# Edge-phase gate logits on the Vector engine as fused multiply-reduce, with the semaphores around it and the side one-hot staging re-counted

A Trainium2 kernel in raw Bass, reviewed for correctness before it was run.

## The reference

~~~python
import numpy as np
import jax
import jax.numpy as jnp
def _softmax(x, axis=-1):
    return jax.nn.softmax(x, axis=axis)
def _gelu(x):
    return jax.nn.gelu(x, approximate=True)
def _silu(x):
    return jax.nn.silu(x)
def _sigmoid(x):
    return jax.nn.sigmoid(x)
def _layernorm(x, axis=-1, eps=1e-05):
    m = jnp.mean(x, axis=axis, keepdims=True)
    v = jnp.var(x, axis=axis, keepdims=True)
    return (x - m) / jnp.sqrt(v + eps)
def _scatter_add(tgt, idx, src, axis=0):
    return tgt.at[idx].add(src)
def _segment_sum(src, seg, n):
    return jax.ops.segment_sum(src, seg, n)
kernel_name = 'mk_gnn_preln_d2_gnn_r8_d6ea26'
def setup_inputs(seed: int=0):
    np.random.seed(seed)
    _w = jnp.asarray
    def _rec_inputs():
        import jax
        import jax.numpy as jnp
        _gk = jax.random.key(seed)
        x = -0.0001006 + 1 * jax.random.normal(jax.random.fold_in(_gk, 1), (12500, 96), jnp.float32)
        src = jax.random.randint(jax.random.fold_in(_gk, 2), (400000,), 0, 12500, jnp.int32)
        dst = jax.random.randint(jax.random.fold_in(_gk, 3), (400000,), 0, 12500, jnp.int32)
        _o = jnp.argsort(dst, stable=True)
        src = src[_o]
        dst = dst[_o]
        edge_attr_32 = 0.000196303 + 1.00016 * jax.random.normal(jax.random.fold_in(_gk, 11), (400000, 32), jnp.float32)
        edge_weight = jax.random.uniform(jax.random.fold_in(_gk, 13), (400000,), jnp.float32, 0.0, 0.999998)
        return (x, src, dst, edge_attr_32, edge_weight)
    x, src, dst, edge_attr_32, edge_weight = _rec_inputs()
    def _L0_gnn_setup():
        import jax, jax.numpy as jnp
        import numpy as np
        N, E = (6250, 100000)
        ND, ED = (96, 32)
        def _gelu(x):
            return jax.nn.gelu(x, approximate=False)
        key = jax.random.key(seed)
        ks = jax.random.split(key, 16)
        s = lambda fan_in: 1.0 / np.sqrt(fan_in)
        inp = {'x': jax.random.normal(ks[0], (N, ND), jnp.float32), 'edge_index': jax.random.randint(ks[1], (2, E), 0, N, jnp.int32), 'edge_attr': jax.random.normal(ks[2], (E, ED), jnp.float32), 'mW1': jax.random.uniform(ks[3], (ND + ED, ND), jnp.float32, -s(ND + ED), s(ND + ED)), 'mb1': jnp.zeros((ND,), jnp.float32), 'mW2': jax.random.uniform(ks[4], (ND, ND), jnp.float32, -s(ND), s(ND)), 'mb2': jnp.zeros((ND,), jnp.float32), 'gW1': jax.random.uniform(ks[5], (ND + ED, ND), jnp.float32, -s(ND + ED), s(ND + ED)), 'gb1': jnp.zeros((ND,), jnp.float32), 'gW2': jax.random.uniform(ks[6], (ND, 1), jnp.float32, -s(ND), s(ND)), 'gb2': jnp.zeros((1,), jnp.float32), 'uW1': jax.random.uniform(ks[7], (2 * ND, ND), jnp.float32, -s(2 * ND), s(2 * ND)), 'ub1': jnp.zeros((ND,), jnp.float32), 'uW2': jax.random.uniform(ks[8], (ND, ND), jnp.float32, -s(ND), s(ND)), 'ub2': jnp.zeros((ND,), jnp.float32), 'ln_g': jnp.ones((ND,), jnp.float32), 'ln_b': jnp.zeros((ND,), jnp.float32)}
        return inp
    _L0_gnn_all = _L0_gnn_setup()
    _L0_gnn_in = {k: v for k, v in _L0_gnn_all.items() if k in ('mW1', 'mb1', 'mW2', 'mb2', 'gW1', 'gb1', 'gW2', 'gb2', 'uW1', 'ub1', 'uW2', 'ub2', 'ln_g', 'ln_b')}
    del _L0_gnn_all
    def _L1_gnn_setup():
        import jax, jax.numpy as jnp
        import numpy as np
        N = 6250
        E = 100000
        D = 96
        N_LAYER = 2
        def _gcn_conv(x, edge_index, edge_weight, W, b):
            n = x.shape[0]
            h = x @ W
            loop = jnp.arange(n, dtype=edge_index.dtype)
            row = jnp.concatenate([edge_index[0], loop])
            col = jnp.concatenate([edge_index[1], loop])
            w = jnp.concatenate([edge_weight, jnp.ones((n,), h.dtype)])
            deg = jax.ops.segment_sum(w, col, num_segments=n)
            deg_safe = jnp.where(deg > 0, deg, 1.0)
            dinv = jnp.where(deg > 0, jax.lax.rsqrt(deg_safe), 0.0)
            norm = dinv[row] * w * dinv[col]
            msg = norm[:, None] * h[row]
            out = jax.ops.segment_sum(msg, col, num_segments=n)
            return out + b
        key = jax.random.key(seed)
        ks = jax.random.split(key, 12)
        s = 1.0 / np.sqrt(D)
        x = jax.random.normal(ks[0], (N, D), jnp.float32)
        edge_index = jax.random.randint(ks[1], (2, E), 0, N, dtype=jnp.int64)
        edge_weight = jax.random.uniform(ks[2], (E,), jnp.float32)
        return {'x': x, 'edge_index': edge_index, 'edge_weight': edge_weight, 'W0': jax.random.normal(ks[3], (D, D), jnp.float32) * s, 'b0': jnp.zeros((D,), jnp.float32), 'W1': jax.random.normal(ks[4], (D, D), jnp.float32) * s, 'b1': jnp.zeros((D,), jnp.float32), 'Wr0': jax.random.normal(ks[5], (D, D), jnp.float32) * s, 'br0': jax.random.normal(ks[6], (D,), jnp.float32) * 0.01, 'Wr1': jax.random.normal(ks[7], (D, D), jnp.float32) * s, 'br1': jax.random.normal(ks[8], (D,), jnp.float32) * 0.01}
    _L1_gnn_all = _L1_gnn_setup()
    _L1_gnn_in = {k: v for k, v in _L1_gnn_all.items() if k in ('W0', 'b0', 'W1', 'b1', 'Wr0', 'br0', 'Wr1', 'br1')}
    del _L1_gnn_all
    return {'x': x, 'src': src, 'dst': dst, 'edge_attr_32': edge_attr_32, 'edge_weight': edge_weight, 'L0_gnn_mW1': _L0_gnn_in['mW1'], 'L0_gnn_mb1': _L0_gnn_in['mb1'], 'L0_gnn_mW2': _L0_gnn_in['mW2'], 'L0_gnn_mb2': _L0_gnn_in['mb2'], 'L0_gnn_gW1': _L0_gnn_in['gW1'], 'L0_gnn_gb1': _L0_gnn_in['gb1'], 'L0_gnn_gW2': _L0_gnn_in['gW2'], 'L0_gnn_gb2': _L0_gnn_in['gb2'], 'L0_gnn_uW1': _L0_gnn_in['uW1'], 'L0_gnn_ub1': _L0_gnn_in['ub1'], 'L0_gnn_uW2': _L0_gnn_in['uW2'], 'L0_gnn_ub2': _L0_gnn_in['ub2'], 'L0_gnn_ln_g': _L0_gnn_in['ln_g'], 'L0_gnn_ln_b': _L0_gnn_in['ln_b'], 'L1_gnn_W0': _L1_gnn_in['W0'], 'L1_gnn_b0': _L1_gnn_in['b0'], 'L1_gnn_W1': _L1_gnn_in['W1'], 'L1_gnn_b1': _L1_gnn_in['b1'], 'L1_gnn_Wr0': _L1_gnn_in['Wr0'], 'L1_gnn_br0': _L1_gnn_in['br0'], 'L1_gnn_Wr1': _L1_gnn_in['Wr1'], 'L1_gnn_br1': _L1_gnn_in['br1']}
def reference(x, src, dst, edge_attr_32, edge_weight, L0_gnn_mW1, L0_gnn_mb1, L0_gnn_mW2, L0_gnn_mb2, L0_gnn_gW1, L0_gnn_gb1, L0_gnn_gW2, L0_gnn_gb2, L0_gnn_uW1, L0_gnn_ub1, L0_gnn_uW2, L0_gnn_ub2, L0_gnn_ln_g, L0_gnn_ln_b, L1_gnn_W0, L1_gnn_b0, L1_gnn_W1, L1_gnn_b1, L1_gnn_Wr0, L1_gnn_br0, L1_gnn_Wr1, L1_gnn_br1):
    import jax
    import jax.numpy as jnp
    def _L0_gnn_ref(x, edge_index, edge_attr, mW1, mb1, mW2, mb2, gW1, gb1, gW2, gb2, uW1, ub1, uW2, ub2, ln_g, ln_b):
        import jax, jax.numpy as jnp
        import numpy as np
        N, E = (6250, 100000)
        ND, ED = (96, 32)
        def _gelu(x):
            return jax.nn.gelu(x, approximate=False)
        src, dst = (edge_index[0], edge_index[1])
        edge_input = jnp.concatenate([x[src], edge_attr], axis=-1)
        messages = _gelu(edge_input @ mW1 + mb1) @ mW2 + mb2
        gates = jax.nn.sigmoid(_gelu(edge_input @ gW1 + gb1) @ gW2 + gb2)
        aggregated = jax.ops.segment_sum(messages * gates, dst, num_segments=x.shape[0])
        combined = jnp.concatenate([x, aggregated], axis=-1)
        update = _gelu(combined @ uW1 + ub1) @ uW2 + ub2
        h = x + update
        mu = jnp.mean(h, axis=-1, keepdims=True)
        var = jnp.mean(jnp.square(h - mu), axis=-1, keepdims=True)
        return (h - mu) * jax.lax.rsqrt(var + 1e-05) * ln_g + ln_b
    def _L1_gnn_ref(x, edge_index, edge_weight, W0, b0, W1, b1, Wr0, br0, Wr1, br1):
        import jax, jax.numpy as jnp
        import numpy as np
        N = 6250
        E = 100000
        D = 96
        N_LAYER = 2
        def _gcn_conv(x, edge_index, edge_weight, W, b):
            n = x.shape[0]
            h = x @ W
            loop = jnp.arange(n, dtype=edge_index.dtype)
            row = jnp.concatenate([edge_index[0], loop])
            col = jnp.concatenate([edge_index[1], loop])
            w = jnp.concatenate([edge_weight, jnp.ones((n,), h.dtype)])
            deg = jax.ops.segment_sum(w, col, num_segments=n)
            deg_safe = jnp.where(deg > 0, deg, 1.0)
            dinv = jnp.where(deg > 0, jax.lax.rsqrt(deg_safe), 0.0)
            norm = dinv[row] * w * dinv[col]
            msg = norm[:, None] * h[row]
            out = jax.ops.segment_sum(msg, col, num_segments=n)
            return out + b
        layers = ((W0, b0, Wr0, br0), (W1, b1, Wr1, br1))
        for W, b, Wr, br in layers:
            h_in = x
            xc = _gcn_conv(x, edge_index, edge_weight, W, b)
            g = jax.nn.sigmoid(h_in @ Wr + br)
            x = jax.nn.relu((1.0 - g) * h_in + g * xc)
        return x
    edge_index = jnp.stack([src, dst])
    h = jnp.maximum(_layernorm(x, axis=-1), 0.0)
    x = x + _L0_gnn_ref(h, edge_index, edge_attr_32, L0_gnn_mW1, L0_gnn_mb1, L0_gnn_mW2, L0_gnn_mb2, L0_gnn_gW1, L0_gnn_gb1, L0_gnn_gW2, L0_gnn_gb2, L0_gnn_uW1, L0_gnn_ub1, L0_gnn_uW2, L0_gnn_ub2, L0_gnn_ln_g, L0_gnn_ln_b)
    h = jnp.maximum(_layernorm(x, axis=-1), 0.0)
    x = x + _L1_gnn_ref(h, edge_index, edge_weight, L1_gnn_W0, L1_gnn_b0, L1_gnn_W1, L1_gnn_b1, L1_gnn_Wr0, L1_gnn_br0, L1_gnn_Wr1, L1_gnn_br1)
    return x
_drawn_inputs = setup_inputs
def setup_inputs(seed=0):
    import zlib
    import numpy as np
    out = dict(_drawn_inputs(seed))
    spreads = {'L0_gnn_mb1': (0.0, 0.1),
     'L0_gnn_mb2': (0.0, 0.1),
     'L0_gnn_gb1': (0.0, 0.8),
     'L0_gnn_ub1': (0.0, 0.276),
     'L0_gnn_ub2': (0.0, 0.1),
     'L0_gnn_ln_g': (1.0, 0.2),
     'L0_gnn_ln_b': (0.0, 0.1),
     'L1_gnn_b0': (0.0, 0.722),
     'L1_gnn_b1': (0.0, 0.398)}
    factors = {'edge_weight': 30.599,
     'L0_gnn_gW1': 4.739,
     'L0_gnn_gW2': 8.0,
     'L1_gnn_br0': 64.0,
     'L1_gnn_br1': 64.0}
    for name, (base, spread) in spreads.items():
        noise = np.random.default_rng([zlib.crc32(name.encode()), seed]).standard_normal(out[name].shape)
        drawn = base * np.exp(spread * noise) if base else spread * noise
        out[name] = jnp.asarray(drawn.astype(out[name].dtype))
    for name, factor in factors.items():
        out[name] = (out[name] * factor).astype(out[name].dtype)
    return out
~~~

## The kernel before

This version passed the check below.

Parts that the change does not touch are left out, as marked.

~~~python
import contextlib
import concourse.bass as bass
import concourse.mybir as mybir
from concourse.alu_op_type import AluOpType as ALU
F32 = mybir.dt.float32
I32 = mybir.dt.int32
BF16 = mybir.dt.bfloat16
F16 = mybir.dt.float16
ACT = mybir.ActivationFunctionType
AX = mybir.AxisListType
N = 12500
E = 400000
D = 96
ED = 32
P = 128
EPS = 1e-5
TILES_PER_CHUNK = 7
CHUNK = P * TILES_PER_CHUNK
CHUNKS = -(-N // CHUNK)
NODES = CHUNKS * CHUNK
CF = TILES_PER_CHUNK * D
QUAD = 4
GROUP = 8
QUADS_PER_ITER = 4
GROUPS_PER_ITER = 2
TILES_PER_ITER = QUAD * QUADS_PER_ITER
ITERS = -(-E // (P * TILES_PER_ITER))
QUADS = ITERS * QUADS_PER_ITER
GROUPS = ITERS * GROUPS_PER_ITER
TILES = ITERS * TILES_PER_ITER
EDGES = TILES * P
WINDOW = 64
WINDOW_LOG2 = 6
ACC = NODES + WINDOW
GATE_ROW = D
DEG_ROW = D + 1
ACC_ROWS = D + 2
H2 = 2 * D
GB = GROUPS // 4
WEIGHT_LOADS = 17 + QUAD
SETUP_STEPS = 21
POOL_CONSTANTS = 12
COUNT_COPIES = 10
MIX_STEPS = 6
PAD_TILES = (EDGES - E) // P
PAD_GROUPS = -(-(EDGES - E) // (P * GROUP))
QUAD_SPARED = [min(QUAD - 1, max(0, PAD_TILES - QUAD * s)) for s in range(QUADS_PER_ITER)]
GROUP_SPARED = [min(GROUP - 1, max(0, PAD_TILES - GROUP * b)) for b in range(GROUPS_PER_ITER)]
HALF = CHUNK // 2
HALVES = 2 * CHUNKS
BLOCKS = CHUNKS * TILES_PER_CHUNK
FAN = 7
OCTET = 8
WIDTH = 20
UNIT_QUADS = 24
UNIT_OCTETS = UNIT_QUADS // 2
SIDE = QUAD * UNIT_QUADS
UNITS = 16
SIDE_TILES = SIDE * UNITS
SIDE_QUADS = SIDE_TILES // QUAD
OCTETS = SIDE_TILES // OCTET
MAIN_TILES = TILES - SIDE_TILES
STEP_SIZE = (2, 4)
PAIR_GROUPS = sum(STEP_SIZE)
STEP_TILES = max(STEP_SIZE) * GROUP
UNIT_STEPS = 4
UNIT_GROUPS = UNIT_STEPS // 2 * PAIR_GROUPS
MAIN_GROUPS = MAIN_TILES // GROUP
LEAD_GROUPS = MAIN_GROUPS - UNITS * UNIT_GROUPS
LEAD_STEPS = 3
STEPS = LEAD_STEPS + UNIT_STEPS * UNITS
UNIT_SLOTS = [(k, slot) for k in range(LEAD_STEPS, LEAD_STEPS + UNIT_STEPS) for slot in range(STEP_SIZE[k % 2])]
STEPS_OF = [(STEPS + 1) // 2, STEPS // 2]
FANS = UNIT_QUADS * WIDTH
OCTET_FANS = 2 * WIDTH
LAST_PLACE = WIDTH - FAN
BANK_BLOCKS = (24, 25, 24, 25)
BANK_FIRST = (0, 24, 49, 73)
HALF_BLOCKS = BLOCKS // 2
HALF_Z = HALF_BLOCKS * FAN
Z_PAD = HALF_Z + 1
BANK_Z = tuple(b * FAN + (b >= HALF_BLOCKS) for b in BANK_FIRST)
WIDE_Z = BLOCKS * WIDTH
PIECES = 14
PIECE_BLOCKS = BLOCKS // PIECES
PIECE_Z = PIECE_BLOCKS * OCTET_FANS
HALF_PIECES = PIECES // 2
RING = 4
RING_TURNS = 2 * PIECES // RING
MIX_UNITS = HALVES // 2
MIX_AFTER = (2, 6)
MIX_STEPS_AT = (1, 3)
TANH_AFTER = (6, 12)
SEGMENT_AFTER = tuple(-(-(m + 1) * PIECES // UNIT_GROUPS) - 1 for m in range(UNIT_GROUPS))
ADD_PARTS = 6
ADD_PART = UNIT_QUADS // ADD_PARTS
LATE_GROUPS = SIDE_TILES // GROUP
MASKED = MAIN_TILES - SIDE_TILES
PASSES = 2 * (N // WINDOW + 1)
NEVER = 1.0e6
ROUNDER = 12582912.0
CONV_SPARED = [min(GROUP - 1, max(0, PAD_TILES - GROUP * b)) for b in range(LEAD_GROUPS)]
SEG_CREDIT, ACC_CREDIT, SIDE_CREDIT = PAIR_GROUPS, PAIR_GROUPS, 1
BANKS = 3
PARTS = 2 * len(BANK_BLOCKS)
QUAD_PARTS = len(BANK_BLOCKS)
BUILT_CREDIT, EVAC_CREDIT, EATEN_CREDIT, OUT_CREDIT = 2 * QUAD_PARTS, BANKS - 1, RING, 2
BUILD_FROM = ITERS - OCTETS
OCTET_PAIRS = OCTETS // 2
SLICES = BUILD_FROM
SLICE = SIDE_TILES // SLICES
ALL_PREP = 35
UPD_ROWS = D + 3
def after(engine, semaphore, value):
    if not (isinstance(value, int) and value <= 0):
        engine.wait_ge(semaphore, value)
class Steps:
    def __init__(self, engine, semaphore, base):
        self.engine, self.semaphore, self.base, self.n = engine, semaphore, base, 0
    def did(self, instruction):
        self.n += 1
        return instruction.then_inc(self.semaphore, 1)
    def wait(self):
        self.engine.wait_ge(self.semaphore, self.base + self.n)
LN_CENTRE = 3
LN_STATS = 6
FIRST_READ = 4
FIRST_STEPS = FIRST_READ + 3
SRC_COPIES = 6
DEG_STEPS = 4
SECOND_X1 = 3
SECOND_CENTRED = SECOND_X1 + LN_CENTRE
SECOND_STEPS = SECOND_CENTRED + 2
COMB_READ = 1
COMB_STEPS = 2
def build(nc, io):
    ctx = contextlib.ExitStack()
    with ctx:
        def sb(name, shape, dt=F32):
            return ctx.enter_context(nc.sbuf_tensor(name, shape, dt))
        def ps(name, columns):
            return ctx.enter_context(nc.psum_tensor(name, [P, columns], F32))
        def sem(name):
            return ctx.enter_context(nc.semaphore(name))
        def dram(name, shape):
            return nc.dram_tensor(name, shape, F32).ap()
        def sb_in(phase, name, shape, dt=F32):
            return phase.enter_context(nc.sbuf_tensor(name, shape, dt))
        src_table = dram("src_table", [CHUNKS, P, TILES_PER_CHUNK * H2])
        conv_table = [dram(f"conv_table{l}", [CHUNKS, P, CF]) for l in range(2)]
        h_src = dram("h_src", [CHUNKS, P, CF])
# ... lines 152 to 159 left out
        dinv_halves = dinv_rows.rearrange("c (h p) k -> (c h) (p k)", h=2)
        src_rows = src_table.rearrange("c p (k f) -> (c p k) f", f=H2)
        conv_rows = [t.rearrange("c p (k f) -> (c p k) f", f=D) for t in conv_table]
        acc = sb("acc", [P, ACC])
        with contextlib.ExitStack() as edges_phase:
            rel = sb_in(edges_phase, "rel", [P, TILES])
            weight = sb_in(edges_phase, "weight", [P, TILES])
            attr = [sb_in(edges_phase, f"attr{b}", [P, 2 * P]) for b in range(GROUPS_PER_ITER)]
            w_attr = sb_in(edges_phase, "w_attr", [P, QUAD * H2])
            lim_g = sb_in(edges_phase, "lim_g", [GB, 8, 4])
            diag = sb_in(edges_phase, "diag", [GB, 5, GB])
# ... lines 171 to 174 left out
        with contextlib.ExitStack() as source_phase:
            s_c0 = sb_in(source_phase, "s_c0", [P, TILES_PER_CHUNK * H2])
            w_src = sb_in(source_phase, "w_src", [D + 1, H2])
            centring = sb_in(source_phase, "centring", [D, D])
        with contextlib.ExitStack() as edges_phase:
            prod = sb_in(edges_phase, "prod", [P, QUAD, D])
            msg = [sb_in(edges_phase, f"msg{b}", [P, QUAD, ACC_ROWS]) for b in range(2)]
            hot = [sb_in(edges_phase, f"hot{b}", [P, QUAD, WINDOW]) for b in range(2)]
# ... lines 183 to 212 left out
        with contextlib.ExitStack() as edges_phase:
            iota_wide = sb_in(edges_phase, "iota_wide", [P, WIDE_Z], F16)
            z_wide = [sb_in(edges_phase, f"one_hot_wide{q}", [P, WIDE_Z], BF16) for q in range(2)]
            iota_lo = sb_in(edges_phase, "iota_lo", [P, P], BF16)
            side_now = sb_in(edges_phase, "side_now", [P, 5, OCTET])
            side_off = sb_in(edges_phase, "side_off", [1, 2 * (QUAD - 1)], I32)
        feat_space = [sb(f"feat_in{p}", [P, CHUNK]) for p in range(2)]
# ... lines 220 to 248 left out
        ln_b = sb("ln_b", [P, D])
        conv_w = [sb(f"conv_w{l}", [D, H2]) for l in range(2)]
        conv_b = [sb(f"conv_b{l}", [D, 1]) for l in range(2)]
        mix_b = [sb(f"mix_b{l}", [D, 1]) for l in range(2)]
# ... lines 253 to 259 left out
        y_s = [y_first, y_second]
        hid_all = sb("hid", [P, QUADS_PER_ITER * QUAD * H2])
        s_c = [s_c0[:, :], hid_all[:, 0:TILES_PER_CHUNK * H2]]
        st = sb("st", [P, 12, TILES_PER_CHUNK])
        rstd = sb("rstd", [P, 3, TILES_PER_CHUNK])
# ... lines 265 to 276 left out
        src_ids = [sb(f"src_ids{h}", [P, GROUPS_PER_ITER * GROUP], I32) for h in range(2)]
        hid = [hid_all[:, QUAD * H2 * s:QUAD * H2 * (s + 1)].rearrange("p (t f) -> p t f", f=H2)
               for s in range(QUADS_PER_ITER)]
        logit = [b[:, CF:CF + QUAD] for b in buf_h]
        gate_t = [b[:, CF + QUAD:CF + 2 * QUAD] for b in buf_h]
        count_i = hid_all[:, QUAD * H2 * 3:QUAD * H2 * 3 + 2 * Z_PAD].bitcast(I32)
        rows_own = [hid_all[:, GROUP * D * b:GROUP * D * (b + 1)] for b in range(3)]
        rows_of = [[rows_own[0], rows_own[1]],
# ... lines 285 to 294 left out
        side_out = streams[0:D, 6 * STEP_TILES + UNIT_QUADS:6 * STEP_TILES + UNIT_QUADS + FANS]
        side_diag = prod[:, :, :].rearrange("p t f -> p (t f)")[:, 0:P]
        dst_f = setup_edges[:, 0:TILES]
        dst_i = dst_f.bitcast(I32)
# ... lines 299 to 306 left out
        px, const = bd[:, 0:512], bd[:, 512:1024]
        iota, gate_w2_now = iota_now[:, :], gate_w2[:, :]
        sums = [sg[0][:, WINDOW * g:WINDOW * (g + 1)] for g in range(GROUPS_PER_ITER)]
        part_bank = [px, const, sg[1]]
# ... lines 311 to 316 left out
        s_edges = sem("edges_in")
        s_pool_const = sem("pool_const")
        s_setup = sem("setup_steps")
        s_setup_pe = sem("setup_pe")
        s_ready = sem("setup_ready")
        s_ones = sem("u_t_ones")
        s_w2 = sem("upd_w2_centred")
        s_bias = sem("bias_ready")
        s_x_in = [sem(f"x_in{p}") for p in range(2)]
        s_src = sem("src_stats")
        s_src_h = sem("src_h")
        s_src_pow = sem("src_pow")
        s_src_t = sem("src_transposed")
        s_src_ht = sem("src_ht")
        s_src_mm = sem("src_product")
        s_src_ev = sem("src_copied")
        s_h_out = [sem(f"h_out{p}") for p in range(2)]
        s_table_out = [sem(f"table_out{p}") for p in range(2)]
        s_ids = [sem(f"ids_in{h}") for h in range(2)]
        s_attr = [sem(f"attr_in{b}") for b in range(GROUPS_PER_ITER)]
        s_gath = [sem(f"gathered{s}") for s in range(QUADS_PER_ITER)]
        s_attr_mm = sem("attr_product")
        s_added = sem("added")
        s_gelu = sem("gelu_done")
        s_prod = sem("gate_products")
        s_dotted = sem("gate_logits")
        s_tanh = sem("tanh_done")
        s_gcol = sem("gate_columns")
        s_gated = sem("gated")
        s_seg = sem("segment_sums")
        s_acc = sem("accumulated")
        s_shift = sem("windows_moved")
        s_window = sem("windows_ready")
        s_counts = sem("counts_copied")
        s_never = sem("never_filled")
        s_rel_out = sem("rel_kept")
        s_prep_in = sem("side_edges_in")
        s_prep = sem("side_steps")
        s_prep_out = sem("side_rel_kept")
        s_pick = sem("side_picked")
        s_yz = sem("one_hots")
        s_built = sem("block_built")
        s_evac = sem("block_copied")
        s_block_out = [sem(f"blocks_kept{h}") for h in range(2)]
        s_feat_src = [sem(f"feat_src_out{p}") for p in range(2)]
        s_feat_in = [sem(f"feat_in{p}") for p in range(2)]
        s_feat_new = [sem(f"feat_new_out{p}") for p in range(2)]
        s_all = sem("side_checked")
        s_all_mm = sem("side_checks_spread")
# ... lines 366 to 406 left out
        def per_node(ap):
            return ap.unsqueeze(2).to_broadcast([P, TILES_PER_CHUNK, D])
        def per_feature(ap, k=TILES_PER_CHUNK):
            return ap.unsqueeze(1).to_broadcast([P, k, D])
        def chunk(t, c):
            return t[bass.ds(c, 1), :, :].rearrange("o p f -> (o p) f")
# ... lines 413 to 426 left out
        def table_slot(k):
            if k < 4:
                return pb[:, 512 * (k // 2) + H2 * (k % 2):512 * (k // 2) + H2 * (k % 2 + 1)]
            return sg[(k - 4) // 2][:, H2 * (k % 2):H2 * (k % 2 + 1)]
        TABLE_SLOTS = [(pb[:, 0:2 * H2], 0, 2), (pb[:, 512:512 + 2 * H2], 2, 2),
                       (sg[0][:, 0:2 * H2], 4, 2), (sg[1][:, 0:H2], 6, 1)]
        out_ps = [sg, table_ps]
        NODE_SLOTS = [(0, 4), (4, 3)]
# ... lines 435 to 457 left out
        def wait_apart(eng, semaphore, value):
            eng.wait_ge(semaphore, value)
            if not isinstance(value, int):
                eng.sem_inc(s_passed, 1)
        def load_rounds(eng):
            return eng.value_load(rounds_i[0:1, 0:1], min_val=1, max_val=N // WINDOW + 1)
# ... lines 464 to 522 left out
        def _(sp):
# ... lines 524 to 535 left out
            for t in range(QUAD):
                sp.dma_start(w_attr[ED * t:ED * (t + 1), H2 * t:H2 * (t + 1)], io["w_attr"]).then_inc(s_weights, 16)
            sp.wait_ge(s_ready, 1)
            rounds = load_rounds(sp)
# ... lines 540 to 553 left out
            table(CHUNKS - 1, (CHUNKS - 1) % 2)
            def store_blocks(o, nb, h, i):
                if i == 0:
                    wait_apart(sp, s_evac, nb * PARTS + (PARTS + EVAC_CREDIT))
                kept = blocks[h][:, :, :].rearrange("p (i c b) z -> p i c (b z)", i=2, c=HALF_PIECES)
                sp.dma_start(adjacency[i][:, :, bass.ds(o, 1), :].rearrange("c p q z -> p c (q z)"),
                             kept[:, i, :, :]).then_inc(s_block_out[h], 16)
            def edges(it, n, first, last, build, ahead, turn):
# ... lines 562 to 568 left out
                for b in range(GROUPS_PER_ITER):
# ... lines 570 to 572 left out
                    if build:
                        o, nb, h, _ = build
                        if not (isinstance(o, int) and o < 2):
                            store_blocks(o - 2, nb - 2, h, b)
            def load_side_edges(c, done):
                cols = bass.ds(MAIN_TILES + c * SLICE, SLICE)
                sp.dma_start(prep_i[0][:, :], io["src_side"][:, bass.ds(c * SLICE, SLICE)]).then_inc(s_prep_in, 16)
                sp.dma_start(prep_i[1][:, :], io["dst"][:, cols]).then_inc(s_prep_in, 16)
                sp.dma_start(prep_i[2][:, :], io["dst"][0:1, cols].partition_broadcast(P)).then_inc(s_prep_in, 16)
            def keep_side_rel(c, done):
                wait_apart(sp, s_prep, done * ALL_PREP + ALL_PREP)
                sp.dma_start(rel_keep[:, bass.ds(MAIN_TILES + MASKED + c * SLICE, SLICE)],
                             prep_rel[:, :]).then_inc(s_prep_out, 16)
            def edges_start(r):
                wait_apart(sp, s_round[0], r + 1)
            def edges_end(r):
                o0 = sp.snap(r * OCTETS)
                for h in range(2):
                    for i in range(2):
                        store_blocks(OCTETS - 2 + h, o0 + (OCTETS - 2 + h), h, i)
                for h in range(2):
                    wait_apart(sp, s_block_out[h], r * (32 * OCTET_PAIRS) + (32 * OCTET_PAIRS + 32))
            sp.wait_ge(s_never, 1)
            sp.sem_inc(s_prep_out, 16)
            sp.sem_inc(s_built, BUILT_CREDIT)
            sp.sem_inc(s_evac, EVAC_CREDIT)
            for h in range(2):
                sp.sem_inc(s_block_out[h], 32)
            edge_pass(sp, rounds, edges, edges_end, round_start=edges_start, alone=1,
                      part=load_side_edges, end=keep_side_rel, turns=True)
            def store_table(c, l):
                sp.wait_ge(tb[l]["scaled"], 2 * c + 2)
                sp.dma_start(chunk(conv_table[l], c), table_chunk(c)).then_inc(tb[l]["out"], 16)
            def store_feat(c, p):
                sp.wait_ge(s_up_ht, 4 * c + 4)
                sp.dma_start(whole_chunk(feat_keep[0], c), feat_c[p][:, :]).then_inc(s_feat_new[p], 16)
            def update(c, p, pair):
                further = not is_at(c, CHUNKS - 2, CHUNKS - 1)
                if further:
                    sp.wait_ge(s_up_u, c + 1)
                    load_feat(sp, c + 2, p)
                    sp.wait_ge(s_first, FIRST_STEPS * c + FIRST_READ)
                    load_hidden(sp, c + 2, p)
                if not is_at(c, 0, 1):
                    store_feat(c - 2, p)
                    store_table(c - 2, 0)
                sp.wait_ge(s_second, SECOND_STEPS * c + SECOND_X1)
                sp.dma_start(chunk(x1_keep, c), x_c[p][:, :]).then_inc(s_x1_out, 16)
                if further:
                    sp.wait_ge(s_second, SECOND_STEPS * c + SECOND_CENTRED)
# ... lines 623 to 634 left out
            for l in range(2):
# ... lines 636 to 659 left out
                def conv_unit(u, n0, u0, h0, late, mix, more, s=cv[l], m=mx):
# ... lines 661 to 674 left out
                    if mix:
                        wait_apart(sp, m["done"], h0 + u * 2 + 3)
                        store_mix_half(u * 2 + 1)
                sp.sem_inc(cv[l]["seg"], SEG_CREDIT)
                sp.sem_inc(cv[l]["acc"], ACC_CREDIT)
                sp.sem_inc(cv[l]["added"], SIDE_CREDIT)
                sp.sem_inc(cv[l]["eaten"], EATEN_CREDIT)
                sp.sem_inc(cv[l]["out"], OUT_CREDIT)
                if l == 0:
                    sp.sem_inc(mx["done"], 1)
                    sp.sem_inc(mx["out"], 32)
                with sp.Fori(0, passes) as p:
                    wait_apart(sp, s_round[l + 1], p + 1)
# ... lines 688 to 740 left out
        def _(pool):
# ... lines 742 to 777 left out
            def gather(it, n, first, last, build, ahead, turn):
                h, loaded = turn
                wait_apart(pool, s_ids[h], 16 * loaded + 16)
                for s in range(QUADS_PER_ITER):
                    if not first:
                        wait_apart(pool, s_gated, QUADS_PER_ITER * (n - 1) + s + 1)
                    for t in range(QUAD_SPARED[s] if first else 0, QUAD):
                        j = QUAD * s + t
                        pool.indirect_dma_start(
                            out=hid[s][:, t, :], out_offset=None, in_=src_rows,
                            in_offset=bass.IndirectOffsetOnAxis(ap=src_ids[h][:, j:j + 1], axis=0),
                        ).then_inc(s_gath[s], 16)
            def gather_end(r):
                wait_apart(pool, s_acc, r * GROUPS + GROUPS)
                gathers_back(pool, s_gath, [gathered(ITERS - 1, QUAD, less) for less in QUAD_SPARED], s_round[0])
            pool.sem_inc(s_round[0], 1)
            edge_pass(pool, rounds, gather, gather_end, turns=True)
            def x_plus_b(c, p, pair):
# ... lines 796 to 798 left out
            def update(c, p, pair):
# ... lines 800 to 803 left out
                pool.wait_ge(s_up_u, c + 1)
                pool.tensor_copy(columns(acc, c, D), zero[0:D, :].to_broadcast([D, CHUNK])).then_inc(s_acc0[1], 1)
                pool.wait_ge(s_second, SECOND_STEPS * c + SECOND_STEPS)
                inverse_root(11, 1).then_inc(s_second_pow, 1)
                if not is_at(c, CHUNKS - 1):
                    x_plus_b(c + 1, 1 - p, pair + p)
            pool.sem_inc(s_round[1], 1)
            x_plus_b(0, 0, 0)
            over_chunks(pool, update)
            passes = load_passes(pool)
            for l in range(2):
# ... lines 815 to 843 left out
                if l == 0:
                    wait_apart(pool, s_round[1], passes + 1)
                    pool.sem_inc(s_round[2], 1)
                    with pool.Fori(0, CHUNKS) as c:
                        pool.wait_ge(cb[0]["steps"], COMB_STEPS * c + COMB_READ)
                        pool.tensor_copy(columns(acc, c, D), zero[0:D, :].to_broadcast([D, CHUNK])).then_inc(s_acc0[2], 1)
        @block.tensor
        def _(pe):
# ... lines 852 to 886 left out
            pe.wait_ge(s_src_ev, SRC_COPIES * CHUNKS)
            def attr_product(n, s, free):
                if s % 2 == 0:
                    pe.wait_ge(s_attr[s // 2], 16 * n + 16)
                if free:
                    pe.wait_ge(s_added, QUADS_PER_ITER * n + s - 1)
                for h in range(2):
                    last = nc.tensor.matmul(
                        attr_ps[s % 2][:, 512 * h:512 * h + 2 * H2], attr[s // 2][:, P * (s % 2):P * (s % 2 + 1)],
                        w_attr[:, 2 * H2 * h:2 * H2 * (h + 1)], start=True, stop=True)
                last.then_inc(s_attr_mm, 1)
            def bank_free(i):
                if i >= BANKS:
                    return i - BANKS + 1
                return max(j for j in range(PARTS) if j % BANKS == i) + 1 - PARTS
            def load_places(nb):
                wait_apart(pe, s_pick, nb + 1)
                _, places = nc.values_load_multi_w_load_instructions(
                    side_off[0:1, :], engines=[mybir.EngineType.PE], min_val=0, max_val=LAST_PLACE,
                    skip_runtime_bounds_check_because="DVE has bounded them")
                return [(0, *places[0:QUAD - 1]), (0, *places[QUAD - 1:])]
            def build_part(i, nb, places):
                q, b = divmod(i, QUAD_PARTS)
                if b == 0:
                    pe.wait_ge(s_yz, nb * OCTET + QUAD * (q + 1))
                pe.wait_ge(s_evac, nb * PARTS + (EVAC_CREDIT + bank_free(i)))
                m, first, z0 = BANK_BLOCKS[b], BANK_FIRST[b], BANK_Z[b]
                flat = part_bank[i % BANKS][:, 0:WIDTH * m]
                out = flat.rearrange("p (b w) -> p b w", w=WIDTH)
                wide = z_wide[q][:, WIDTH * first:WIDTH * (first + m)]
                nc.tensor.matmul(flat, y_s[q][0][:, 0, :], wide, start=True, stop=False)
                for k in (1, 2):
                    nc.tensor.matmul(out[:, :, 0:FAN], y_s[q][0][:, k, :],
                                     wide.rearrange("p (b w) -> p b w", w=WIDTH)[:, :, 0:FAN], start=False, stop=False)
                for t in range(1, QUAD):
                    for k in range(3):
                        op = nc.tensor.matmul(out[:, :, bass.ds(places[q][t], FAN)], y_s[q][t][:, k, :],
                                              z_s[q][t][:, z0:z0 + FAN * m].rearrange("p (b d) -> p b d", d=FAN),
                                              start=False, stop=(t == QUAD - 1 and k == 2))
                op.then_inc(s_built, 1)
            def edges(it, n, first, last, build, ahead):
                if build:
                    nb = build[1]
                    places = load_places(nb)
                if first:
                    for s in range(3):
                        attr_product(n, s, s == 2)
                for s in range(QUADS_PER_ITER):
                    if s + 3 < QUADS_PER_ITER:
# ... lines 936 to 938 left out
                    if build:
                        build_part(2 * s, nb, places)
                    pe.wait_ge(s_gated, QUADS_PER_ITER * n + s + 1)
                    if s % 2 == 0 and not (first and s == 0):
# ... lines 943 to 948 left out
                    if build:
                        build_part(2 * s + 1, nb, places)
            def edges_end(r):
                pe.wait_ge(s_acc, r * GROUPS + GROUPS)
# ... lines 953 to 994 left out
            for l in range(2):
# ... lines 996 to 1017 left out
                def mix_products(h, m=mx, l=l):
                    pe.wait_ge(m["in"], h * 32 + 32)
                    pe.wait_ge(m["done"], h + 1)
                    nc.tensor.matmul(gate_ps, conv_w[l][:, D:H2], feat_half[:, :], start=True, stop=True)
                    nc.tensor.matmul(own_ps, conv_w[l][:, 0:D], feat_half[:, :], start=True, stop=True).then_inc(m["gate"], 1)
                def conv_unit(u, w, n0, u0, h0, loaded, mix, s=cv[l]):
# ... lines 1024 to 1059 left out
        def _(act):
            act.wait_ge(s_pool_const, POOL_CONSTANTS)
            nc.scalar.activation(act_warm[:, :], ones[:, 0:1], ACT.Gelu).then_inc(s_bias, 1)
            act.wait_ge(s_weights, 16 * WEIGHT_LOADS)
            nc.scalar.activation(gate_b2_half[:, :], gate_b2[:, :], ACT.Copy, scale=0.5).then_inc(s_bias, 1)
            act.wait_ge(s_setup_pe, 1)
            nc.scalar.activation(msg_upd[:, :], px[0:D + 1, 400:400 + D], ACT.Copy).then_inc(s_bias, 1)
            for l in range(2):
                nc.scalar.activation(mix_b_half[l][:, :], mix_b[l][:, :], ACT.Copy, scale=0.5).then_inc(s_bias, 1)
            act.wait_ge(s_bias, 5)
            def copy_transposed(c, p, pair, semaphore, kept):
# ... lines 1071 to 1100 left out
            def tanh(n, s, free):
                act.wait_ge(s_dotted, QUADS_PER_ITER * n + s + 1)
                if free:
                    act.wait_ge(s_gated, QUADS_PER_ITER * n + s - 1)
                nc.scalar.activation(gate_t[s % 2][:, :], logit[s % 2][:, :], ACT.Tanh,
                                     bias=gate_b2_half[:, 0:1], scale=0.5).then_inc(s_tanh, 1)
            def weigh(n, s):
                act.wait_ge(s_gcol, QUADS_PER_ITER * n + s + 1)
# ... lines 1109 to 1111 left out
                op.then_inc(s_gated, 1)
            def keep_part(i, nb, h, w):
                q, b = divmod(i, QUAD_PARTS)
                if i == 0:
                    act.wait_ge(s_block_out[h], w * 32 + 32)
                act.wait_ge(s_built, nb * PARTS + (i + 1 + BUILT_CREDIT))
                m, first = BANK_BLOCKS[b], BANK_FIRST[b]
                nc.scalar.activation(
# ... lines 1120 to 1184 left out
            for l in range(2):
# ... lines 1186 to 1199 left out
                def mix_tanh(h, m=mx, l=l):
                    act.wait_ge(m["gate"], h + 1)
                    nc.scalar.activation(mix_c, gate_ps, ACT.Tanh, bias=mix_b_half[l][:, 0:1],
                                         scale=0.5).then_inc(m["tanh"], 1)
                def conv_unit(u, w, u0, h0, mix, more, s=cv[l]):
                    nu = act.snap(u0 + u)
# ... lines 1206 to 1214 left out
                    nc.scalar.activation(side_out, side_ps[w], ACT.Copy,
                                         scale=side_flag[0:D, 0:1]).then_inc(s["out"], 1)
                def conv_pair(v, u0, h0, mix, more=True):
                    for w in range(2):
# ... lines 1219 to 1239 left out
        def _(dve):
# ... lines 1241 to 1247 left out
            def spread(do, squares, i):
                do.did(v.tensor_reduce(st[:, i + 2, :], tiles(squares), AX.X, ALU.add))
                do.wait()
                do.did(v.tensor_scalar(st[:, i + 3, :], st[:, i + 2, :], 1.0 / D, EPS, ALU.mult, ALU.add))
# ... lines 1252 to 1275 left out
            by_group = rel[:, :].rearrange("p (g t) -> p g t", t=GROUP)
            do.did(v.tensor_reduce(lim[:, 0, :], by_group, AX.X, ALU.min))
            do.did(v.tensor_reduce(lim[:, 1, :], by_group, AX.X, ALU.max))
            padded = rel[:, 0:PAD_GROUPS * GROUP]
            masked = dst_f[:, 0:PAD_GROUPS * GROUP]
# ... lines 1281 to 1283 left out
            do.did(v.tensor_reduce(lim[:, 1, 0:PAD_GROUPS], masked.rearrange("p (g t) -> p g t", t=GROUP),
                                   AX.X, ALU.max))
            source(0, 0, 0)
            dve.wait_ge(s_setup_pe, 2)
            do.did(v.tensor_reduce(lim_g[:, 0, :], pa[0:GB, 0:512].rearrange("g (q p) -> g q p", p=P), AX.X, ALU.min))
            do.did(v.tensor_reduce(lim_g[:, 1, :], pb[0:GB, 0:512].rearrange("g (q p) -> g q p", p=P), AX.X, ALU.max))
            do.wait()
            do.did(v.tensor_tensor(lim_g[:, 2, :], lim_g[:, 1, :], lim_g[:, 0, :], ALU.subtract))
            do.wait()
            do.did(v.tensor_reduce(span[:, 0:1], lim_g[:, 2, :], AX.X, ALU.max))
            dve.wait_ge(s_pool_const, POOL_CONSTANTS)
            for q in range(4):
# ... lines 1296 to 1298 left out
            dve.wait_ge(s_setup_pe, 3)
            do.did(v.tensor_reduce(top[:, 0:1], sg[0][:, 0:GB], AX.X, ALU.max))
            do.did(v.tensor_copy(first_base[:, :], sg[1][:, 0:GROUPS]))
            do.wait()
# ... lines 1303 to 1312 left out
            assert do.n == SETUP_STEPS
            dve.sem_inc(s_ready, 1)
            over_chunks(dve, source, begin=1)
            new_source(CHUNKS - 1, (CHUNKS - 1) % 2)
# ... lines 1317 to 1344 left out
            rounds = load_rounds(dve)
            v.tensor_tensor(by_group, by_group, first_base[:, :].unsqueeze(2).to_broadcast([P, GROUPS, GROUP]),
                            ALU.subtract).then_inc(s_window, 1)
            dve.wait_ge(s_window, 1)
            v.tensor_reduce(w2_mean[:, 0:1], upd_w2[:, 0:D], AX.X, ALU.add).then_inc(s_w2, 1)
            dve.wait_ge(s_w2, 1)
            v.tensor_scalar(w2_mean[:, 1:2], w2_mean[:, 0:1], -1.0 / D, None, ALU.mult).then_inc(s_w2, 1)
            dve.wait_ge(s_w2, 2)
            v.tensor_tensor(upd_w2[:, 0:D], upd_w2[:, 0:D], w2_mean[:, 1:2].to_broadcast([UPD_ROWS, D]),
                            ALU.add).then_inc(s_w2, 1)
            dve.wait_ge(s_acc0[0], 1)
            dve.wait_ge(s_src_ev, SRC_COPIES * CHUNKS)
            def dst_quad(it, s):
                return rel[:, bass.ds(it * TILES_PER_ITER + QUAD * s, QUAD)].unsqueeze(2).to_broadcast([P, QUAD, WINDOW])
            def add(it, n, s):
                i = QUADS_PER_ITER * n + s
                dve.wait_ge(s_gath[s], gathered(it, QUAD, QUAD_SPARED[s]))
                dve.wait_ge(s_attr_mm, i + 1)
                pair = hid[s][:, :, :].rearrange("p (b t) f -> p b (t f)", b=2)
                v.tensor_tensor(pair, attr_ps[s % 2][:, :].rearrange("p (b c) -> p b c", b=2)[:, :, 0:2 * H2], pair,
                                ALU.add).then_inc(s_added, 1)
            def dot(n, s, first):
                i = QUADS_PER_ITER * n + s
                dve.wait_ge(s_gelu, i + 1)
                if not first:
                    dve.wait_ge(s_dotted, i)
                v.tensor_tensor(prod[:, :, :], hid[s][:, :, D:H2],
                                gate_w2_now.unsqueeze(1).to_broadcast([P, QUAD, D]), ALU.mult).then_inc(s_prod, 1)
                dve.wait_ge(s_prod, i + 1)
                v.tensor_reduce(logit[s % 2][:, :], prod[:, :, :], AX.X, ALU.add).then_inc(s_dotted, 1)
            def gate(it, n, s, free):
                i = QUADS_PER_ITER * n + s
                m = msg[s % 2]
                if free:
                    dve.wait_ge(s_seg, i - 1)
                v.tensor_tensor(hot[s % 2][:, :, :], iota.unsqueeze(1).to_broadcast([P, QUAD, WINDOW]),
                                dst_quad(it, s), ALU.is_equal)
                v.tensor_copy(m[:, :, DEG_ROW], weight[:, bass.ds(it * TILES_PER_ITER + QUAD * s, QUAD)])
                dve.wait_ge(s_tanh, i + 1)
                v.tensor_scalar(m[:, :, GATE_ROW], gate_t[s % 2][:, :], 0.5, 0.5, ALU.mult, ALU.add).then_inc(s_gcol, 1)
            def pick_sides(o, nb):
                cols = bass.ds(o * OCTET, OCTET)
                dve.wait_ge(s_built, nb * PARTS + (BUILT_CREDIT - PARTS + 1))
                v.tensor_copy(side_now[:, 0:4, :], side_res[:, 0:4, cols])
                v.tensor_copy(side_now[:, 4, :], side_z[:, cols])
                v.tensor_copy(side_off[0:1, :].rearrange("p (q t) -> p q t", q=2),
                              side_res[0:1, 4, cols].rearrange("p (q t) -> p q t", q=2)[:, :, 1:QUAD]).then_inc(s_pick, 1)
            def spread_sides(q, t0, nb):
                if q == 0 and t0 == 0:
                    dve.wait_ge(s_pick, nb + 1)
                if t0 == 0:
                    dve.wait_ge(s_built, nb * PARTS + (QUAD_PARTS * (q - 1) + BUILT_CREDIT))
                for t in (t0, t0 + 1):
                    place = side_now[:, 4, QUAD * q + t:QUAD * q + t + 1]
                    if t == 0:
                        v.tensor_scalar(z_wide[q][:, :], iota_wide[:, :], place, None, ALU.is_equal)
                    else:
                        v.tensor_scalar(z_s[q][t][:, :], iota_z[:, :], place, None, ALU.is_equal)
                    v.scalar_tensor_tensor(out=y_s[q][t][:, :, :], in0=iota_lo[:, :].unsqueeze(1).to_broadcast([P, 3, P]),
                                           scalar=side_now[:, 0, QUAD * q + t:QUAD * q + t + 1],
                                           in1=side_now[:, 1:4, QUAD * q + t].unsqueeze(2).to_broadcast([P, 3, P]),
                                           op0=ALU.is_equal, op1=ALU.mult).then_inc(s_yz, 1)
            def window_sum(it, n, g, first):
                add_window(it, n, g, ACC_ROWS, first, s_seg, QUADS_PER_ITER * n + 2 * g + 2, s_acc)
            def edges(it, n, first, last, build, ahead):
                if first:
                    add(it, n, 0)
                    add(it, n, 1)
# ... lines 1413 to 1443 left out
            def side_edges(c, done):
                do = Steps(dve, s_prep, done * ALL_PREP)
                cols = bass.ds(MAIN_TILES + c * SLICE, SLICE)
                w_out = [side_part(1 + k, c) for k in range(3)]
                quad_base = by_quad(base_e)[:, :, 0:1].to_broadcast([P, SLICE // QUAD, QUAD])
                dve.wait_ge(s_prep_in, done * 48 + 48)
                dve.wait_ge(s_prep_out, done * 16 + 16)
# ... lines 1451 to 1479 left out
                do.did(v.scalar_tensor_tensor(out=k_b, in0=base_e, scalar=float(TILES_PER_CHUNK), in1=k_a,
                                              op0=ALU.mult, op1=ALU.add))
                do.did(v.tensor_reduce(side_ok[:, bass.ds(c, 1)], ok, AX.X, ALU.min))
                do.wait()
                do.did(v.tensor_scalar(c_a, q_b, 0.5, 1.0 / P, ALU.add, ALU.mult))
# ... lines 1485 to 1744 left out
def kernel(x, src, dst, edge_attr_32, edge_weight, **w):
# ... lines 1746 to 1788 left out
    for name, a in arrays.items():
        a = np.ascontiguousarray(a)
        in_map["in_" + name] = a
        io[name] = nc.dram_tensor("in_" + name, a.shape, mybir.dt.from_np(a.dtype), kind="ExternalInput").ap()
    io["out"] = nc.dram_tensor("out_nodes", [CHUNKS, P, CF], F32, kind="ExternalOutput").ap()
# ... lines 1794 to 1797 left out
~~~

## The change

The gate logit of each edge tile is a dot product of the gated half of `hid` with `gate_w2`. The change computes it with one `tensor_tensor_reduce` per tile, so the product buffer is no longer read back and the wait between multiply and reduce goes away with its semaphore `s_prod`. Because that wait also held back later Vector work, `pick_sides` now waits explicitly until the previous block's one-hots are finished. `s_yz` gets a starting credit of one so that the wait has a positive value for the first block too.

~~~diff
--- before.py
+++ after.py
@@ -104,8 +104,9 @@
 BANKS = 3
 PARTS = 2 * len(BANK_BLOCKS)
 QUAD_PARTS = len(BANK_BLOCKS)
 BUILT_CREDIT, EVAC_CREDIT, EATEN_CREDIT, OUT_CREDIT = 2 * QUAD_PARTS, BANKS - 1, RING, 2
+YZ_CREDIT = 1
 BUILD_FROM = ITERS - OCTETS
 OCTET_PAIRS = OCTETS // 2
 SLICES = BUILD_FROM
 SLICE = SIDE_TILES // SLICES
@@ -337,9 +338,8 @@
         s_gath = [sem(f"gathered{s}") for s in range(QUADS_PER_ITER)]
         s_attr_mm = sem("attr_product")
         s_added = sem("added")
         s_gelu = sem("gelu_done")
-        s_prod = sem("gate_products")
         s_dotted = sem("gate_logits")
         s_tanh = sem("tanh_done")
         s_gcol = sem("gate_columns")
         s_gated = sem("gated")
@@ -594,8 +594,9 @@
                     wait_apart(sp, s_block_out[h], r * (32 * OCTET_PAIRS) + (32 * OCTET_PAIRS + 32))
             sp.wait_ge(s_never, 1)
             sp.sem_inc(s_prep_out, 16)
             sp.sem_inc(s_built, BUILT_CREDIT)
+            sp.sem_inc(s_yz, YZ_CREDIT)
             sp.sem_inc(s_evac, EVAC_CREDIT)
             for h in range(2):
                 sp.sem_inc(s_block_out[h], 32)
             edge_pass(sp, rounds, edges, edges_end, round_start=edges_start, alone=1,
@@ -907,9 +908,9 @@
                 return [(0, *places[0:QUAD - 1]), (0, *places[QUAD - 1:])]
             def build_part(i, nb, places):
                 q, b = divmod(i, QUAD_PARTS)
                 if b == 0:
-                    pe.wait_ge(s_yz, nb * OCTET + QUAD * (q + 1))
+                    pe.wait_ge(s_yz, nb * OCTET + (QUAD * (q + 1) + YZ_CREDIT))
                 pe.wait_ge(s_evac, nb * PARTS + (EVAC_CREDIT + bank_free(i)))
                 m, first, z0 = BANK_BLOCKS[b], BANK_FIRST[b], BANK_Z[b]
                 flat = part_bank[i % BANKS][:, 0:WIDTH * m]
                 out = flat.rearrange("p (b w) -> p b w", w=WIDTH)
@@ -1367,12 +1368,13 @@
                 i = QUADS_PER_ITER * n + s
                 dve.wait_ge(s_gelu, i + 1)
                 if not first:
                     dve.wait_ge(s_dotted, i)
-                v.tensor_tensor(prod[:, :, :], hid[s][:, :, D:H2],
-                                gate_w2_now.unsqueeze(1).to_broadcast([P, QUAD, D]), ALU.mult).then_inc(s_prod, 1)
-                dve.wait_ge(s_prod, i + 1)
-                v.tensor_reduce(logit[s % 2][:, :], prod[:, :, :], AX.X, ALU.add).then_inc(s_dotted, 1)
+                for t in range(QUAD):
+                    op = v.tensor_tensor_reduce(out=prod[:, t, :], in0=hid[s][:, t, D:H2], in1=gate_w2_now, scale=1.0,
+                                                scalar=0.0, op0=ALU.mult, op1=ALU.add,
+                                                accum_out=logit[s % 2][:, t:t + 1])
+                op.then_inc(s_dotted, 1)
             def gate(it, n, s, free):
                 i = QUADS_PER_ITER * n + s
                 m = msg[s % 2]
                 if free:
@@ -1384,8 +1386,9 @@
                 v.tensor_scalar(m[:, :, GATE_ROW], gate_t[s % 2][:, :], 0.5, 0.5, ALU.mult, ALU.add).then_inc(s_gcol, 1)
             def pick_sides(o, nb):
                 cols = bass.ds(o * OCTET, OCTET)
                 dve.wait_ge(s_built, nb * PARTS + (BUILT_CREDIT - PARTS + 1))
+                dve.wait_ge(s_yz, nb * OCTET + YZ_CREDIT)
                 v.tensor_copy(side_now[:, 0:4, :], side_res[:, 0:4, cols])
                 v.tensor_copy(side_now[:, 4, :], side_z[:, cols])
                 v.tensor_copy(side_off[0:1, :].rearrange("p (q t) -> p q t", q=2),
                               side_res[0:1, 4, cols].rearrange("p (q t) -> p q t", q=2)[:, :, 1:QUAD]).then_inc(s_pick, 1)
~~~

## The check

The check is the build for the chip, then a run in the instruction-level simulator with its race detector on. The run must end, and the outputs must be finite and agree with the reference within bounds. The ways it can end:

A. it passes
B. a data race: two accesses to the same memory (SBUF, PSUM or DRAM) that nothing orders, a PSUM bank conflict among them
C. a semaphore race: a wait that different increments can meet, or an increment or clear that is not ordered with a wait and can change what the wait sees
D. deadlock or hang: instructions wait on each other for ever, whether the build finds the cycle, the simulator stops, or the run times out
E. NaN or inf turns up in an output or on the way
F. wrong values: finite, but they differ from the reference by more than the check allows
G. a read of memory that was never written or still holds another tile's data, or an access out of bounds
H. the build refuses the kernel: no space, an operand or instruction that the hardware rules do not allow, or a check of the builder such as low-precision accumulation
I. the chip stops the program with an error

## The review, before the run

The riskiest part is the ordering that the removed wait gave for free. `dve.wait_ge(s_prod, i + 1)` held the Vector queue until everything issued before it was complete. The Trainium skill (VectorE: DVE Perf Modes) says that same-engine order alone does not make a dependent access safe. Each same-engine hazard therefore needs another wait.

**`side_now`.** `spread_sides` reads it as pointer scalars, and the next `pick_sides` overwrites it.
- The existing wait on `s_built` is `nb*8 + (8-8+1)`. Minus the credit of 8, it proves only part 0 of block nb-1.
- Part 0 needs only the q=0 one-hots, so the q=1 reads stay open.
- The new `dve.wait_ge(s_yz, nb * OCTET + YZ_CREDIT)` closes this. Each block adds 2×4 = 8 increments, so `nb*8+1` means the credit plus every spread of blocks 0..nb-1.
- It cannot wait on later work. `side_now` has one copy, so every spread of nb-1 must already precede this pick in program order.

**`s_yz` counts.**
- PE waits for `nb*8 + 4(q+1) + 1`: 5 and 9 for block 0, then 13 and 17. These match 1 + 4 and 1 + 8, and so on.
- There are two incrementers, SP and DVE. The first pick waits for 1, which only `sp.sem_inc(s_yz, YZ_CREDIT)` can supply, and all DVE increments follow that pick. No PE threshold can be met by extra DVE increments standing in for the credit.
- SP issues the credit beside the `s_built` credit that the same pick already needs, so it adds no new cycle.

**`prod`.** It is now only written within the phase. The four slices `prod[:, t, :]` are disjoint. The next dot keeps `dve.wait_ge(s_dotted, i)`, which covers the overwrite. The first dot of a later pass follows gates that waited on `s_tanh`, and that in turn waited on `s_dotted`.

**`logit`.** The four columns are disjoint, and only the last op increments `s_dotted`. The code already relies on in-order Vector completion this way: `hot` and `DEG_ROW` are covered by the increment for `GATE_ROW`, and the three copies in `pick_sides` by the last one. Reuse against ACT's `tanh(i-2)` never depended on `s_prod`, which is a Vector-only semaphore.

**`hid`.** Reads wait for `s_gelu`. The gather overwrites it after `s_gated`, which ACT raises after `s_gcol`, issued later on DVE than the dot.

**`acc` windows.** `add_window` is not shown. Two dots should lie between successive windows, except at a pass's end. The retained `s_dotted` wait in the second dot proves that work before the first one is complete, and gate's `s_tanh` wait gives the same edge.

**`side_res`, `side_z`.** They are read by pick, and `spread_sides` then waits for `s_pick`, so next-pass writes follow. The `side_edges` scratch is guarded by `s_prep_out`, which SP raises after all 35 steps.

**`y_s`, `z_s`, `z_wide`, `side_off`.** Their `s_built` and `s_pick` waits are unchanged. PSUM bank use is unchanged.

**Shapes and dtypes.** `hid[s][:, t, D:H2]`, `gate_w2_now` and `prod[:, t, :]` are all [128, 96], and `accum_out` is [128, 1]. `hid` and `prod` are F32, and the inputs start at partition 0. `scale=1.0` and `scalar=0.0` with mult then add give the same dot product up to rounding. Nothing reads `prod` or `logit` before a write.

**Removed name.** The only shown uses of `s_prod` were in `dot`. A use in omitted code would break the build, but the diff context gives no sign of one.

The place that deserves the least trust is a same-engine Vector hazard in the omitted `edges` body or `add_window` that leaned on `s_prod`. Next is whether the builder accepts `tensor_tensor_reduce` with these operands.

Chances: A 0.79, B 0.08, C 0.02, D 0.02, E 0.01, F 0.02, G 0.01, H 0.04, I 0.01.
Forecast: A

## The result

The version passed the check. It also gave the right result on a Trainium2 chip.

## An earlier try

An earlier version of this change failed with a data race:

~~~text
RaceCondition: Single-core race (core 0)
WRITE(side_now) without proper synchronization with prior op READ(side_now) which is DVE instruction #518, but this WRITE is only synchronized with DVE instructions through #513.
Prior Instruction I-12143 : DVE TensorScalarPtr out=[dt.bfloat16@one_hot_src12_set:[[384, 128], [1, 384]]] in=[dt.bfloat16@iota_lo_set:[[128, 128], [0, 3], [1, 128]], dt.float32@side_now_set+6:[[40, 128], [1, 1]], dt.float32@side_now_set+14:[[40, 128], [8, 3], [0, 128]]] op0=AluOpType.is_equal reverse0=False op1=AluOpType.mult reverse1=False apply_transpose=False is_tensor_scalar_addr=False is_scalar_tensor_tensor=True is_tensor_tensor_scan=False negate_second_output=False  update:S[one_hots]++1
Current Instruction I-12166 : DVE TensorCopy out=[dt.float32@side_now_set:[[40, 128], [1, 32]]] in=[dt.bfloat16@side_res_set:R[DVE_tmp_12173][[7680, 128], [1536, 4], [1, 8]]] 
~~~

From that version to this one:

~~~diff
--- before.py
+++ after.py
@@ -99,18 +99,19 @@
 PASSES = 2 * (N // WINDOW + 1)
 NEVER = 1.0e6
 ROUNDER = 12582912.0
 CONV_SPARED = [min(GROUP - 1, max(0, PAD_TILES - GROUP * b)) for b in range(LEAD_GROUPS)]
 SEG_CREDIT, ACC_CREDIT, SIDE_CREDIT = PAIR_GROUPS, PAIR_GROUPS, 1
 BANKS = 3
 PARTS = 2 * len(BANK_BLOCKS)
 QUAD_PARTS = len(BANK_BLOCKS)
 BUILT_CREDIT, EVAC_CREDIT, EATEN_CREDIT, OUT_CREDIT = 2 * QUAD_PARTS, BANKS - 1, RING, 2
+YZ_CREDIT = 1
 BUILD_FROM = ITERS - OCTETS
 OCTET_PAIRS = OCTETS // 2
 SLICES = BUILD_FROM
 SLICE = SIDE_TILES // SLICES
 ALL_PREP = 35
 UPD_ROWS = D + 3
 def after(engine, semaphore, value):
     if not (isinstance(value, int) and value <= 0):
         engine.wait_ge(semaphore, value)
@@ -588,18 +589,19 @@
                 o0 = sp.snap(r * OCTETS)
                 for h in range(2):
                     for i in range(2):
                         store_blocks(OCTETS - 2 + h, o0 + (OCTETS - 2 + h), h, i)
                 for h in range(2):
                     wait_apart(sp, s_block_out[h], r * (32 * OCTET_PAIRS) + (32 * OCTET_PAIRS + 32))
             sp.wait_ge(s_never, 1)
             sp.sem_inc(s_prep_out, 16)
             sp.sem_inc(s_built, BUILT_CREDIT)
+            sp.sem_inc(s_yz, YZ_CREDIT)
             sp.sem_inc(s_evac, EVAC_CREDIT)
             for h in range(2):
                 sp.sem_inc(s_block_out[h], 32)
             edge_pass(sp, rounds, edges, edges_end, round_start=edges_start, alone=1,
                       part=load_side_edges, end=keep_side_rel, turns=True)
             def store_table(c, l):
                 sp.wait_ge(tb[l]["scaled"], 2 * c + 2)
                 sp.dma_start(chunk(conv_table[l], c), table_chunk(c)).then_inc(tb[l]["out"], 16)
             def store_feat(c, p):
@@ -901,19 +903,19 @@
             def load_places(nb):
                 wait_apart(pe, s_pick, nb + 1)
                 _, places = nc.values_load_multi_w_load_instructions(
                     side_off[0:1, :], engines=[mybir.EngineType.PE], min_val=0, max_val=LAST_PLACE,
                     skip_runtime_bounds_check_because="DVE has bounded them")
                 return [(0, *places[0:QUAD - 1]), (0, *places[QUAD - 1:])]
             def build_part(i, nb, places):
                 q, b = divmod(i, QUAD_PARTS)
                 if b == 0:
-                    pe.wait_ge(s_yz, nb * OCTET + QUAD * (q + 1))
+                    pe.wait_ge(s_yz, nb * OCTET + (QUAD * (q + 1) + YZ_CREDIT))
                 pe.wait_ge(s_evac, nb * PARTS + (EVAC_CREDIT + bank_free(i)))
                 m, first, z0 = BANK_BLOCKS[b], BANK_FIRST[b], BANK_Z[b]
                 flat = part_bank[i % BANKS][:, 0:WIDTH * m]
                 out = flat.rearrange("p (b w) -> p b w", w=WIDTH)
                 wide = z_wide[q][:, WIDTH * first:WIDTH * (first + m)]
                 nc.tensor.matmul(flat, y_s[q][0][:, 0, :], wide, start=True, stop=False)
                 for k in (1, 2):
                     nc.tensor.matmul(out[:, :, 0:FAN], y_s[q][0][:, k, :],
                                      wide.rearrange("p (b w) -> p b w", w=WIDTH)[:, :, 0:FAN], start=False, stop=False)
@@ -1379,18 +1381,19 @@
                     dve.wait_ge(s_seg, i - 1)
                 v.tensor_tensor(hot[s % 2][:, :, :], iota.unsqueeze(1).to_broadcast([P, QUAD, WINDOW]),
                                 dst_quad(it, s), ALU.is_equal)
                 v.tensor_copy(m[:, :, DEG_ROW], weight[:, bass.ds(it * TILES_PER_ITER + QUAD * s, QUAD)])
                 dve.wait_ge(s_tanh, i + 1)
                 v.tensor_scalar(m[:, :, GATE_ROW], gate_t[s % 2][:, :], 0.5, 0.5, ALU.mult, ALU.add).then_inc(s_gcol, 1)
             def pick_sides(o, nb):
                 cols = bass.ds(o * OCTET, OCTET)
                 dve.wait_ge(s_built, nb * PARTS + (BUILT_CREDIT - PARTS + 1))
+                dve.wait_ge(s_yz, nb * OCTET + YZ_CREDIT)
                 v.tensor_copy(side_now[:, 0:4, :], side_res[:, 0:4, cols])
                 v.tensor_copy(side_now[:, 4, :], side_z[:, cols])
                 v.tensor_copy(side_off[0:1, :].rearrange("p (q t) -> p q t", q=2),
                               side_res[0:1, 4, cols].rearrange("p (q t) -> p q t", q=2)[:, :, 1:QUAD]).then_inc(s_pick, 1)
             def spread_sides(q, t0, nb):
                 if q == 0 and t0 == 0:
                     dve.wait_ge(s_pick, nb + 1)
                 if t0 == 0:
                     dve.wait_ge(s_built, nb * PARTS + (QUAD_PARTS * (q - 1) + BUILT_CREDIT))
~~~

## Which parts matter

Each of these was run through the same check:

- the change without its part at lines 341 to 341 (from `s_prod = sem("gate_products")`) of the kernel before: passed the check
- the change without its part at lines 911 to 911 (from `pe.wait_ge(s_yz, nb * OCTET + QUAD * (q + 1))`) of the kernel before: failed with a data race ("RaceCondition: Single-core race (core 0) / READ(one_hot_dst13) without proper synchronization with prior op WRITE(one_hot_dst13) which is DVE instruction #13698, but this READ is only synchronized with DVE instructions through #13697. / Prior Instruction I-12728 : DVE TensorScalarPtr out=[dt.bfloat16@one_hot_dst13_set:[[688, 128], [1, 688]]] in=[dt.float16@iota_z_set:[[688, 128], [1, 688]], dt.float32@side_now_set+39:[[40, 128], [1, 1]]] op0=AluOpType.is_equal reverse0=False op1=AluOpType.bypass reverse1=False apply_transpose=False is_tensor_scalar_addr=")

## Why

The riskiest effect is on Vector accesses that the change does not edit. The old `dot` waited with `dve.wait_ge(s_prod, i + 1)` before its reduce. That wait held later Vector work until everything issued earlier on that engine was known complete. Fusing the two steps removes the wait, so anything that leaned on it alone needs its own.

**`side_now`.** `spread_sides` reads it as pointer scalars, and the next `pick_sides` overwrites it.
- The older wait, `nb * PARTS + (BUILT_CREDIT - PARTS + 1)`, is `nb*8 + 1`. Less the credit of 8, it proves part 0 of block nb-1.
- Part 0 runs after PE's q=0 wait, so it vouches for the q=0 one-hots only.
- The earlier try, without the credit and the new wait, failed exactly there: a write of `side_now` against a read by the op that fills `one_hot_src12`. Its scalar is at `side_now+6`, which is row 0, column 4·1+2, so q=1, t=2.
- The message says the write was ordered only through Vector instruction #513, and the read was #518.
- The new `dve.wait_ge(s_yz, nb * OCTET + YZ_CREDIT)` asks for the credit plus all 8 spreads of every earlier block. The last op of each tile that reads `side_now` carries the increment, so the reads of both its ops are covered.

**The credit and PE.** `sp.sem_inc(s_yz, YZ_CREDIT)` shifts every value of `s_yz` by one, so every waiter must shift too.
- PE now waits for `nb * OCTET + (QUAD * (q + 1) + YZ_CREDIT)`: 5 and 9 for block 0, which is 1+4 and 1+8.
- With PE's old threshold and the credit kept, the run failed with a race on `one_hot_dst13`, that is `z_s[1][3]`.
- There the q=1 wait of `nb*8 + 8` is met by the credit plus seven spreads of the block, ending with `y_s[1][2]`. The next Vector op in the loop is the write of `z_s[1][3]`. The message fits: write #13698, synchronised only through #13697.

**The first block.** Its pick waits for 1. On the Vector queue the pick comes first and the spreads that increment `s_yz` come after it, so only SP's credit can release it. With the wait at 1 and no credit, DVE would wait on increments queued behind itself (not run).

**`prod` and `logit`.** `prod` is no longer read back in `dot`. The four ops write disjoint slices and columns, and `op.then_inc(s_dotted, 1)` sits on the last one. ACT's `tanh` waits for it, and the detector accepted that one increment for all four. The retained `dve.wait_ge(s_dotted, i)` orders the next overwrite of `prod`, except where `first` skips it. With scale 1.0, start 0.0, mult and add, the value is the same dot product, and the output stayed within bounds.

**The removed semaphore.** Keeping `s_prod` declared but unused also passed, so that line has no effect on correctness.

Not settled: the pass shows that no race was found in the parts left out, `add_window` and the body of `edges`, but not which wait covers each access there. Nor does it show why the part-out run was caught at q=1 and not at q=0, where PE's threshold was equally short. Whether a wait for zero would have served in place of the credit was not run.

## On a chip

The chip run gave the right result, with the fused op's accumulator output in use, which the Trainium skill (VectorE: DVE Perf Modes) describes as a second instruction that reads the accumulator. That a run came out right does not by itself show that every ordering holds. No timing is given, so whether four fused ops beat one multiply and one reduce rests on nothing shown.

## The review in hindsight

The forecast was right. The step that decided it was treating the removed wait as a fence for unrelated Vector work, and then counting what the older wait really proved: "it proves only part 0 of block nb-1" and "the q=1 reads stay open". The earlier try failed on precisely a q=1 read of `side_now`.

The second deciding count was PE's thresholds, "These match 1 + 4 and 1 + 8". The run with the old threshold confirms that this line was needed.

One small gap remains under `logit`. The review says reuse against `tanh` "never depended on `s_prod`", which says what does not order the two and does not name what does. A shown line that can order them is `dve.wait_ge(s_tanh, i + 1)` in `gate`; the wait on `s_gelu` in `dot` may do so too, depending on ACT's order. The place of `gate` relative to the later `dot` is in the part of `edges` left out.

## What to carry to other kernels

When a fused instruction lets a same-engine wait be deleted, list every later access on that engine that the wait also covered, including buffers the fused code never touches; here the one the detector reported was `side_now`. Check what each remaining wait proves by subtracting its credit and naming the exact producer step. When a semaphore gains a starting credit, move every wait on it by the same amount: one threshold left behind was one increment short, so the reader was not ordered after the last tile's writes.
